# A change to a kernel

A Trainium2 kernel in raw Bass. Each change is traced through the code before it is run; then its result is given, and at the end why.

## The inputs

From the reference program:

~~~python
kernel_name = 'mk_gnn_ffn_d4_gnn_r32_202eb6'
~~~

The reference program's inputs, by name, type and shape:

~~~text
x: float32 [3125, 256]
src: int32 [50000]
dst: int32 [50000]
L0_gnn_W: float32 [256, 256]
L0_gnn_att_src: float32 [4, 64]
L0_gnn_att_dst: float32 [4, 64]
L0_gnn_bias: float32 [256]
L0_ffn_router_w: float32 [8, 256]
L0_ffn_w1: float32 [8, 256, 256]
L0_ffn_b1: float32 [8, 256]
L0_ffn_w2: float32 [8, 256, 256]
L0_ffn_b2: float32 [8, 256]
L1_gnn_W1: float32 [256, 256]
L1_gnn_a1_src: float32 [4, 64]
L1_gnn_a1_dst: float32 [4, 64]
L1_gnn_W2: float32 [256, 256]
L1_gnn_a2_src: float32 [1, 256]
L1_gnn_a2_dst: float32 [1, 256]
L1_ffn_U_i: float32 [256, 256]
L1_ffn_V_i: float32 [256, 256]
L1_ffn_b_i: float32 [256]
L1_ffn_U_f: float32 [256, 256]
L1_ffn_V_f: float32 [256, 256]
L1_ffn_b_f: float32 [256]
L1_ffn_U_c: float32 [256, 256]
L1_ffn_V_c: float32 [256, 256]
L1_ffn_b_c: float32 [256]
L1_ffn_U_o: float32 [256, 256]
L1_ffn_V_o: float32 [256, 256]
L1_ffn_b_o: float32 [256]
L2_gnn_W1: float32 [256, 256]
L2_gnn_b1: float32 [256]
L2_gnn_W2: float32 [256, 256]
L2_gnn_b2: float32 [256]
L2_gnn_W3: float32 [256, 256]
L2_gnn_b3: float32 [256]
L2_ffn_Wr: float32 [256, 8]
L2_ffn_br: float32 [8]
L2_ffn_ln_g: float32 [8, 256]
L2_ffn_ln_b: float32 [8, 256]
L2_ffn_W1: float32 [8, 256, 1024]
L2_ffn_b1: float32 [8, 1024]
L2_ffn_W2: float32 [8, 1024, 256]
L2_ffn_b2: float32 [8, 256]
L3_gnn_W: float32 [256, 256]
L3_ffn_Wg: float32 [256, 8]
L3_ffn_bg: float32 [8]
L3_ffn_W1: float32 [8, 256, 512]
L3_ffn_b1: float32 [8, 512]
L3_ffn_W2: float32 [8, 512, 256]
L3_ffn_b2: float32 [8, 256]
~~~

## The kernel

This version passes the check below. Parts that the changes do not touch are left out, as marked.

~~~python
import concourse.bass as bass
from concourse import mybir
from contextlib import ExitStack, contextmanager
N, E, D = 3125, 50000, 256
P, T = 125, 25
NN = N * N
HUGE = 1.0e30
CAP = 3.0e38
TOL = 2.0 ** -18
EPS = 1e-5
class Unit:
    def __init__(self, sem):
        self.sem, self.count, self.queue = sem, 0, []
class Program:
    NAMES = ("tensor", "vector", "scalar", "gpsimd", "sync")
    def __init__(self, nc, tag, lanes):
        self.nc = nc
        self.units = {n: Unit(nc.alloc_semaphore(f"{tag}_{n}")) for n in self.NAMES}
        self.lanes = [[nc.alloc_semaphore(f"{tag}_dma{i}"), 0] for i in range(lanes)]
    def add(self, name, fn, waits):
        u = self.units[name]
        u.count += 1
        u.queue.append((fn, [w for w in waits if w is not None], u.sem, 1))
        return (u.sem, u.count)
    def pe(self, fn, *waits):
        return self.add("tensor", fn, waits)
    def ve(self, fn, *waits):
        return self.add("vector", fn, waits)
    def se(self, fn, *waits):
        return self.add("scalar", fn, waits)
    def ge(self, fn, *waits):
        return self.add("gpsimd", fn, waits)
    def dma(self, lane, fn, *waits, by="sync"):
        at = self.lanes[lane]
        at[1] += 16
        self.units[by].queue.append((fn, [w for w in waits if w is not None], at[0], 16))
        return (at[0], at[1])
    def hold(self, name, *waits):
        self.units[name].queue.append((None, [w for w in waits if w is not None], None, 0))
    def flush(self):
        nc = self.nc
        with nc.Block() as block:
            for name in self.NAMES:
                queue, self.units[name].queue = self.units[name].queue, []
                def body(e, queue=queue):
                    passed = {}
                    if not queue:
                        e.nop()
                    for fn, waits, sem, by in queue:
                        for s, v in waits:
                            if passed.get(s.num, 0) < v:
                                e.wait_ge(s, v)
                                passed[s.num] = v
                        if fn is not None:
                            fn(e).then_inc(sem, by)
                block_of(block, name)(body)
    def numbers(self):
        nums = [u.sem.num for u in self.units.values()] + [s.num for s, _ in self.lanes]
        assert max(nums) - min(nums) + 1 == len(nums)
        return range(min(nums), max(nums) + 1)
    def rewind(self):
        for u in self.units.values():
            u.count = 0
        for lane in self.lanes:
            lane[1] = 0
def block_of(block, name):
    return {"tensor": block.tensor, "vector": block.vector, "scalar": block.scalar,
            "gpsimd": block.gpsimd, "sync": block.sync}[name]
class Ring:
    def __init__(self, items):
        self.items, self.free, self.at = list(items), [None] * len(items), -1
    def take(self):
        self.at = (self.at + 1) % len(self.items)
        return self.items[self.at], self.free[self.at], self.at
    def give(self, i, mark):
        self.free[i] = mark
def program(nc, a, upto=99, start=0):
    f32, bf16, i32 = mybir.dt.float32, mybir.dt.bfloat16, mybir.dt.int32
    ALU = mybir.AluOpType
    ACT = mybir.ActivationFunctionType
    AX = mybir.AxisListType
    p = Program(nc, "m", 24)
    q = Program(nc, "r", 1)
    top = ExitStack()
    names = [0]
    def sb(ctx, shape, dt=f32):
        names[0] += 1
        return ctx.enter_context(nc.sbuf_tensor(f"sb{names[0]}", shape, dt))
    @contextmanager
    def phase():
        with ExitStack() as ctx:
            yield ctx
            p.flush()
    A1 = nc.dram_tensor("adj", (NN + 128, 1), f32).ap()
    NEG = nc.dram_tensor("neg", (T, P, N), bf16).ap()
    ROWS = [nc.dram_tensor(f"rows{i}", (T * 4, P), f32).ap() for i in range(3)]
    KD = nc.dram_tensor("keys", (P, 400), f32).ap()
    adj = A1[0:NN, :].rearrange("(t p i) o -> t p (i o)", p=P, i=N)
    with top:
        PS = top.enter_context(nc.psum_tensor("ps", [128, 8, 512], f32))
        X = sb(top, [P, T, D])
        ident = sb(top, [128, 128])
        ones = sb(top, [128, 128])
        epsc = sb(top, [128, 1])
        deg = sb(top, [P, T])
        dis0 = sb(top, [P, T])
        dis1 = sb(top, [P, T])
        def bank(i, n=512, rows=128):
            return PS[0:rows, i, 0:n]
        def layernorm(ctx, src, dst, *waits):
            st = sb(ctx, [P, T, 6])
            mv = sb(ctx, [P, T, 2])
            rs = sb(ctx, [P, T, 2])
            for t in range(T):
                m = p.ve(lambda e, t=t: e.bn_stats(st[:, t, :], src[:, t, :]), *waits)
            for t in range(T):
                m = p.ve(lambda e, t=t: e.bn_aggr(mv[:, t, :], st[:, t, :]), m)
            m = p.se(lambda e: e.activation(rs[:, :, 0], mv[:, :, 1], ACT.Sqrt, bias=epsc[0:P, :]), m)
            m = p.ve(lambda e: e.reciprocal(rs[:, :, 1], rs[:, :, 0]), m)
            marks = []
            for t in range(T):
                marks.append(p.ve(lambda e, t=t: e.tensor_scalar(
                    dst[:, t, :], src[:, t, :], mv[:, t, 0:1], rs[:, t, 1:2], ALU.subtract, ALU.mult), m))
            return marks
        turn = [0]
        def evacuate(out, src, *marks):
            turn[0] += 1
            if turn[0] % 2:
                return p.se(lambda e: e.activation(out, src, ACT.Copy), *marks)
            return p.ve(lambda e: e.tensor_copy(out, src), *marks)
        def transposed(src, dst, marks, banks):
            out = []
            for g in range(7):
                ts = range(4 * g, min(4 * g + 4, T))
                both = []
                for h in range(2):
                    b, free, i = banks.take()
                    def go(e, ts=ts, h=h, b=b):
                        for n, t in enumerate(ts):
                            r = e.transpose(PS[:, b, n * P:n * P + P],
                                            src[:, t, h * 128:h * 128 + 128], ident[0:P, 0:P])
                        return r
                    m = p.pe(go, free, marks[ts[-1]])
                    n = len(ts) * P
                    m = evacuate(dst[:, h, 500 * g:500 * g + n], bank(b, n), m)
                    banks.give(i, m)
                    both.append(m)
                out.append(both)
            return out
        def rows_gemm(XT, W, marks, banks, sink, *waits):
            for t0 in range(0, T, 2):
                ts = range(t0, min(t0 + 2, T))
                b, free, i = banks.take()
                def go(e, ts=ts, b=b):
                    for n, t in enumerate(ts):
                        for k in range(2):
                            r = e.matmul(PS[0:P, b, n * D:n * D + D], XT[:, k, t * P:t * P + P],
                                         W[:, k, :], start=k == 0, stop=k == 1)
                    return r
                m = p.pe(go, free, *marks[ts[-1] // 4], *marks[ts[0] // 4], *waits)
                banks.give(i, sink(b, ts, m))
        def small_gemm(XT, W, n, marks, b, free, *waits):
            def go(e):
                for t in range(T):
                    for k in range(2):
                        r = e.matmul(PS[0:P, b, t * n:t * n + n], XT[:, k, t * P:t * P + P],
                                     W[:, k, :], start=k == 0, stop=k == 1)
                return r
            return p.pe(go, free, *[m for ms in marks for m in ms], *waits)
        def broadcast_row(ap, parts):
            return ap.unsqueeze(0).broadcast_to([parts, ap.shape[0]])
        with phase() as ctx:
            z = p.ge(lambda e: e.memset(ident[:, :], 0.0))
            p.ge(lambda e: e.affine_select(out=ident[:, :], in_=ident[:, :], compare_op=ALU.not_equal,
                                           fill=1.0, base=0, pattern=[[-1, 128]], channel_multiplier=1), z)
            p.ge(lambda e: e.memset(ones[:, :], 1.0))
            p.ge(lambda e: e.memset(epsc[:, :], EPS))
            p.hold("sync", p.dma(0, lambda e: e.dma_start(X[:, :, :], a["x"].rearrange("(t p) d -> p t d", p=P))))
        def edges(ctx):
            C, G = 400, 40
            se_, de = sb(ctx, [P, C], i32), sb(ctx, [P, C], i32)
            key = sb(ctx, [P, C])
            R = sb(ctx, [P, P, G])
            Q = sb(ctx, [P, G, P])
            low = sb(ctx, [P, P])
            cnt = sb(ctx, [P, C])
            dup = sb(ctx, [P, C])
            spare = sb(ctx, [P, 1])
            idx = sb(ctx, [P, C], i32)
            zero = sb(ctx, [P, N])
            z = p.ve(lambda e: e.memset(zero[:, :], 0.0))
            for t in range(T):
                zd = p.dma(3, lambda e, t=t: e.dma_start(adj[t], zero[:, :]), z)
            zd = p.dma(3, lambda e: e.dma_start(A1[NN:NN + 125, :], zero[:, 0:1]), z)
            l1 = p.dma(1, lambda e: e.dma_start(se_[:, :], a["src"].rearrange("(p c) -> p c", p=P)))
            l2 = p.dma(2, lambda e: e.dma_start(de[:, :], a["dst"].rearrange("(p c) -> p c", p=P)))
            m1 = p.ge(lambda e: e.memset(low[:, :], 1.0))
            m1 = p.ge(lambda e: e.affine_select(out=low[:, :], in_=low[:, :], compare_op=ALU.is_gt, fill=0.0,
                                                base=0, pattern=[[-1, P]], channel_multiplier=1), m1)
            m2 = p.ge(lambda e: e.iota(spare[:, :], [[0, 1]], base=NN, channel_multiplier=1,
                                       allow_small_or_imprecise_dtypes=True))
            k0 = p.ve(lambda e: e.scalar_tensor_tensor(key[:, :], se_[:, :], float(N), de[:, :],
                                                       ALU.mult, ALU.add), l1, l2)
            kd = p.dma(4, lambda e: e.dma_start(KD, key[:, :]), k0)
            flat = KD.rearrange("p c -> (p c)").unsqueeze(0).broadcast_to([P, P * C])\
                .rearrange("q (f c) -> q f c", c=C)
            read, done = None, None
            for g in range(C // G):
                s = slice(g * G, g * G + G)
                ld = p.dma(5, lambda e, s=s: e.dma_start(R[:, :, :], flat[:, :, s]), kd, read)
                m = p.ve(lambda e, s=s: e.tensor_tensor(
                    Q[:, :, :], R[:, :, :].rearrange("p f c -> p c f"),
                    key[:, s].unsqueeze(2).broadcast_to([P, G, P]), ALU.is_equal), ld, done)
                read = m
                m = p.ve(lambda e, s=s: e.tensor_reduce(cnt[:, s], Q[:, :, :], AX.X, ALU.add), m)
                m = p.ve(lambda e, s=s: e.tensor_tensor(
                    Q[:, :, :], Q[:, :, :], low[:, :].unsqueeze(1).broadcast_to([P, G, P]), ALU.mult), m, m1)
                m = p.ve(lambda e, s=s: e.tensor_reduce(dup[:, s], Q[:, :, :], AX.X, ALU.max), m)
                done = m
            m = p.ve(lambda e: e.tensor_scalar(zero[:, 0:C], key[:, :], spare[:, 0:1], None, ALU.subtract),
                     m, m2, zd)
            m = p.ve(lambda e: e.tensor_scalar(dup[:, :], dup[:, :], -1.0, 1.0, ALU.mult, ALU.add), m)
            m = p.ve(lambda e: e.tensor_tensor(zero[:, 0:C], zero[:, 0:C], dup[:, :], ALU.mult), m)
            m = p.ve(lambda e: e.tensor_scalar(idx[:, :], zero[:, 0:C], spare[:, 0:1], None, ALU.add), m)
            last = zd
            for c in range(C):
                last = p.dma(23, lambda e, c=c: e.indirect_dma_start(
                    A1, bass.IndirectOffsetOnAxis(idx[:, c:c + 1], 0), cnt[:, c:c + 1], None,
                    compute_op=ALU.add), m, last, by="gpsimd")
            p.hold("gpsimd", last)
        with phase() as ctx:
            edges(ctx)
        with phase() as ctx:
            tiles = Ring([sb(ctx, [P, T, P]) for _ in range(2)])
            outs = Ring([sb(ctx, [P, N], bf16) for _ in range(2)])
            banks = Ring(range(8))
            cols = A1[0:NN, :].rearrange("(t p i) o -> p t (i o)", p=P, i=N)
            dp = sb(ctx, [P, T, 7])
            z = p.ve(lambda e: e.memset(dp[:, :, :], 0.0))
            for bk in range(T):
                tile, free, i = tiles.take()
                ld = p.dma(1 + i, lambda e, tile=tile, bk=bk: e.dma_start(
                    tile[:, :, :], cols[:, :, bk * P:bk * P + P]), free)
                o, ofree, oi = outs.take()
                for g in range(7):
                    js = range(4 * g, min(4 * g + 4, T))
                    b, bfree, bi = banks.take()
                    def go(e, js=js, b=b, tile=tile):
                        for n, j in enumerate(js):
                            r = e.transpose(PS[0:P, b, n * P:n * P + P], tile[:, j, :], ident[0:P, 0:P])
                        return r
                    n = len(js) * P
                    last = p.pe(go, ld, bfree)
                    m = p.ve(lambda e, b=b, n=n, g=g, bk=bk: e.tensor_reduce(
                        dp[:, bk, g:g + 1], bank(b, n, P), AX.X, ALU.add), last, z)
                    m = p.ve(lambda e, b=b, n=n, g=g, o=o: e.tensor_scalar(
                        o[:, 500 * g:500 * g + n], bank(b, n, P), 0.0, -HUGE, ALU.is_equal, ALU.mult),
                        ofree)
                    banks.give(bi, m)
                tiles.give(i, last)
                outs.give(oi, p.dma(3 + oi, lambda e, o=o, bk=bk: e.dma_start(NEG[bk], o[:, :]), m, by="scalar"))
            p.hold("scalar", *outs.free)
            m = p.ve(lambda e: e.tensor_reduce(deg[:, :], dp[:, :, :], AX.X, ALU.add), m)
            tmp = sb(ctx, [P, T, 3])
            m1 = p.ve(lambda e: e.tensor_scalar(tmp[:, :, 0], deg[:, :], 1.0, None, ALU.add), m)
            m1 = p.se(lambda e: e.activation(tmp[:, :, 0], tmp[:, :, 0], ACT.Sqrt), m1)
            m1 = p.ve(lambda e: e.reciprocal(dis0[:, :], tmp[:, :, 0]), m1)
            m1 = p.ve(lambda e: e.tensor_scalar(tmp[:, :, 1], deg[:, :], 1.0, None, ALU.max), m1)
            m1 = p.se(lambda e: e.activation(tmp[:, :, 1], tmp[:, :, 1], ACT.Sqrt), m1)
            m1 = p.ve(lambda e: e.reciprocal(tmp[:, :, 1], tmp[:, :, 1]), m1)
            m1 = p.ve(lambda e: e.tensor_scalar(tmp[:, :, 2], deg[:, :], 0.0, None, ALU.is_gt), m1)
            p.ve(lambda e: e.tensor_tensor(dis1[:, :], tmp[:, :, 1], tmp[:, :, 2], ALU.mult), m1)
        def to_rows(ctx, cols, n, ROW, bank_i, lane, *waits):
            k = T * n
            tmp = sb(ctx, [k, P])
            flat = cols.rearrange("p t n -> p (t n)")
            m = p.pe(lambda e: e.transpose(PS[0:k, bank_i, 0:P], flat, ident[0:P, 0:P]), *waits)
            m = p.se(lambda e: e.activation(tmp[:, :], PS[0:k, bank_i, 0:P], ACT.Copy), m)
            return p.dma(lane, lambda e: e.dma_start(ROW[0:k, :], tmp[:, :]), m)
        def from_row(row, ROW, n, h, lane, *waits):
            src = ROW[0:T * n, :].rearrange("(t n) i -> n t i", n=n)[h]
            return p.dma(lane, lambda e: e.dma_start(
                row[:, :].rearrange("p (t i) -> p t i", i=P),
                src.unsqueeze(0).broadcast_to([P, T, P])), *waits)
        def attention(ctx, H, C, HA, SD, loops, finish):
            M = sb(ctx, [P, T, H])
            c1 = sb(ctx, [P, T, H])
            c2 = sb(ctx, [P, T, H])
            s2 = sb(ctx, [P, T, H])
            s8 = sb(ctx, [P, T, H])
            sc = sb(ctx, [P, T, H])
            with ExitStack() as c:
                SR = [sb(c, [P, N]) for _ in range(H)]
                negs = Ring([sb(c, [P, N], bf16) for _ in range(3)])
                junk = Ring([sb(c, [P, N], bf16) for _ in range(2)])
                notI = sb(c, [P, P])
                ni = p.ve(lambda e: e.tensor_scalar(notI[:, :], ident[0:P, 0:P], -1.0, 1.0, ALU.mult, ALU.add))
                m = p.ve(lambda e: e.tensor_copy(sc[:, :, :], SD[:, :, 0:H]))
                m = to_rows(c, sc[:, :, :], H, ROWS[0], 0, 11, m)
                marks = [from_row(SR[h], ROWS[0], H, h, 12 + h, m) for h in range(H)]
                for b in range(T):
                    neg, free, i = negs.take()
                    ld = p.dma(1 + i, lambda e, neg=neg, b=b: e.dma_start(neg[:, :], NEG[b]), free)
                    if loops:
                        ld = p.ve(lambda e, neg=neg, b=b: e.tensor_tensor(
                            neg[:, b * P:b * P + P], neg[:, b * P:b * P + P], notI[:, :], ALU.mult), ld, ni)
                    for h in range(H):
                        j, jfree, ji = junk.take()
                        m = p.ve(lambda e, j=j, neg=neg, h=h, b=b: e.tensor_tensor_reduce(
                            out=j[:, :], in0=neg[:, :], in1=SR[h][:, :], scale=1.0, scalar=-HUGE,
                            op0=ALU.add, op1=ALU.max, accum_out=M[:, b, h:h + 1]), ld, marks[h], jfree)
                        junk.give(ji, m)
                    negs.give(i, m)
                d = SD[:, :, H:2 * H]
                m = p.ve(lambda e: e.tensor_tensor(c1[:, :, :], M[:, :, :], d, ALU.add), m)
                m = p.ve(lambda e: e.scalar_tensor_tensor(M[:, :, :], c1[:, :, :], 0.2, c1[:, :, :],
                                                          ALU.mult, ALU.max), m)
                m = p.ve(lambda e: e.tensor_scalar(c1[:, :, :], d, 0.8, None, ALU.mult), m)
                m = p.ve(lambda e: e.tensor_scalar(s8[:, :, :], SD[:, :, 0:H], 0.8, None, ALU.mult), m)
# ... lines 320 to 323 left out
                r2 = to_rows(c, c2[:, :, :], H, ROWS[2], 2, 17, m)
                p.hold("sync", r1, r2)
                p.flush()
            wide = C > 128
            G = min(H, 2)
            R = [[sb(ctx, [P, N]) for _ in range(2)] for _ in range(G)]
            sets = ([range(0, 7), range(7, 13), range(13, 19), range(19, 25)] if wide else
                    [range(0, 9), range(9, 17), range(17, 25)])
            most = len(sets[0])
            work = Ring([sb(ctx, [P, most * P]) for _ in range(9)])
            ads = Ring([sb(ctx, [P, most * P]) for _ in range(5 if wide else 4)])
            turned = Ring([sb(ctx, [C + 1, most * P]) for _ in range(G)]) if not wide else None
            spare = Ring((6, 7))
            whole = {}
            last = [[None, None] for _ in range(G)]
            added = [[None, None] for _ in range(G)]
            ended = [None] * G
            pending, later = [], []
            count = [0]
            def closing(g, h, tiles, mark):
                if wide:
                    for n, t in enumerate(tiles):
                        s = PS[0:P, n, 0:C + 1].unsqueeze(1)
                        ends = yield from finish(h, t, 1, s, mark)
                        ended[g] = ends
                    return
                OT, free, oi = turned.take()
                marks = []
                for b, (lo, n) in enumerate(pieces(tiles)):
                    marks.append(evacuate(OT[:, lo:lo + n], PS[0:C + 1, 3 * g + b, 0:n], mark, free))
                ended[g] = marks
                yield
                for t0 in range(0, len(tiles), 5):
                    ts = tiles[t0:t0 + 5]
                    b, bfree, bi = spare.take()
                    def go(e, b=b, t0=t0, k=len(ts)):
                        for n in range(k):
                            r = e.transpose(PS[0:P, b, n * (C + 1):(n + 1) * (C + 1)],
                                            OT[:, (t0 + n) * P:(t0 + n + 1) * P], ident[0:C + 1, 0:C + 1])
                        return r
                    m = p.pe(go, bfree, *marks)
                    turned.give(oi, m)
                    yield
                    s = PS[0:P, b, 0:len(ts) * (C + 1)].rearrange("p (t c) -> p t c", c=C + 1)
                    end = yield from finish(h, ts[0], len(ts), s, m)
                    spare.give(bi, end)
                    yield
            def pieces(tiles):
                k = 3 if len(tiles) == 9 else 4
                return [(t * P, k * P) for t in range(0, len(tiles), k)]
            def advance():
                if later and next(later[0], "end") == "end":
                    later.pop(0)
            def second(u):
                h, g, j, tiles, w, wi, ad, ai, ld, first_mark = u
                n = len(tiles) * P
                if loops and j in tiles and ld not in whole:
                    whole[ld] = p.ve(lambda e, at=(j - tiles[0]) * P: e.tensor_tensor(
                        ad[:, at:at + P], ad[:, at:at + P], ident[0:P, 0:P], ALU.add), ld)
                ld = whole.get(ld, ld)
                mk = p.se(lambda e: e.activation(w[:, 0:n], w[:, 0:n], ACT.Exp, bias=s2[:, j, h:h + 1]),
                          first_mark)
                mk = p.ve(lambda e: e.scalar_tensor_tensor(
                    w[:, 0:n], w[:, 0:n], CAP, ad[:, 0:n], ALU.min, ALU.mult), mk, ld)
                masked.setdefault(ai, []).append(mk)
                if g == G - 1:
                    ads.give(ai, masked.pop(ai))
                def go(e):
                    if wide:
                        for n in range(len(tiles)):
                            r = e.matmul(PS[0:P, n, 0:C + 1], w[:, n * P:n * P + P], HA[:, j, h, :],
                                         start=j == 0, stop=j == T - 1)
                    else:
                        for b, (lo, k) in enumerate(pieces(tiles)):
                            r = e.matmul(PS[0:C + 1, 3 * g + b, 0:k], HA[:, j, h, :], w[:, lo:lo + k],
                                         start=j == 0, stop=j == T - 1)
                    return r
# ... lines 401 to 442 left out
        def gat(XTm, banks, ctx, XT, W, WN, AB, H, C, HA, SD):
# ... lines 444 to 450 left out
            b, free, i = banks.take()
            def go(e):
                for k in range(2):
                    for c in range(2):
                        r = e.matmul(PS[:, b, 64 * k:64 * k + 2 * H], wn[:, c, k * 128:k * 128 + 128],
                                     ab[:, c, :], start=c == 0, stop=c == 1)
                return r
# ... lines 458 to 467 left out
            def sink(b, ts, m):
                return evacuate(HA[:, ts[0]:ts[-1] + 1, :, 0:C],
                                bank(b, len(ts) * D, P).rearrange("p (t h c) -> p t h c", h=H, c=C), m)
            rows_gemm(XT, w, XTm, banks, sink, l1)
        def reciprocals(rec, k, s, C, mark):
            m = p.ve(lambda e: e.tensor_scalar(rec[:, 0:k, :], s[:, :, C:C + 1], 1e-16, None, ALU.add), mark)
            m = p.ve(lambda e: e.reciprocal(rec[:, 0:k, :], rec[:, 0:k, :]), m)
            return rec[:, 0:k, :].broadcast_to([P, k, C]), m
        if start < 1 <= upto:
            with phase() as ctx:
                HA = sb(ctx, [P, T, 4, 65])
                SD = sb(ctx, [P, T, 8])
                with ExitStack() as c:
                    XN = sb(c, [P, T, D])
                    XT = sb(c, [128, 2, N])
# ... lines 483 to 492 left out
                bl = p.dma(10, lambda e: e.dma_start(bias[:, :], broadcast_row(a["L0_gnn_bias"], P)))
                def finish(h, t0, k, s, mark):
                    r, m = reciprocals(rec, k, s, 64, mark)
                    end = m = p.ve(lambda e: e.tensor_tensor(o[:, 0:k, :], s[:, :, 0:64], r, ALU.mult), m)
# ... lines 497 to 509 left out
        def routing(ctx, XT, xm, Wr, bias, norm, banks):
            wr = sb(ctx, [128, 2, 8])
            L = sb(ctx, [P, T, 8])
            R = sb(ctx, [P, T, 8])
# ... lines 514 to 531 left out
            iob = io[:, :].unsqueeze(1).broadcast_to([P, T, 8])
            def red(src, op, m):
                return p.ve(lambda e: e.tensor_reduce(s1[:, :, 0], src[:, :, :], AX.X, op), m)
            def tt(out, x, y, op, m, *w):
                return p.ve(lambda e: e.tensor_tensor(out[:, :, :], x[:, :, :] if x is not None else None, y, op),
                            m, *w)
            if norm is not None:
# ... lines 539 to 543 left out
                m = tt(L, L, sx, ALU.mult, m)
            def first(src, out, m):
                m = red(src, ALU.max, m)
                m = tt(K, src, sx, ALU.is_equal, m)
                m = p.ve(lambda e: e.scalar_tensor_tensor(K[:, :, :], K[:, :, :], -8.0, iob, ALU.mult, ALU.add),
                         m, i0)
                m = red(K, ALU.min, m)
                return tt(out, K, sx, ALU.is_equal, m)
# ... lines 552 to 564 left out
        def experts(ctx, XT, xm, Cw, cm, W1, b1, W2, b2, hid, scale, banks1, banks2, xready):
# ... lines 566 to 576 left out
            CT = sb(ctx, [8, N])
            b2s = sb(ctx, [8, D])
            l2 = p.dma(11, lambda e: e.dma_start(b2s[:, :], b2))
            for g in range(7):
                ts = range(4 * g, min(4 * g + 4, T))
                b, free, i = banks1.take()
                def go(e, ts=ts, b=b):
                    for n, t in enumerate(ts):
                        r = e.transpose(PS[0:8, b, n * P:n * P + P], Cw[:, t, :], ident[0:P, 0:P])
                    return r
# ... lines 587 to 591 left out
            for t0 in range(0, T, 2):
                ts = range(t0, min(t0 + 2, T))
                b, free, i = banks2.take()
                def go(e, ts=ts, b=b):
                    for n, t in enumerate(ts):
                        r = e.matmul(PS[0:P, b, n * D:n * D + D], CT[:, t * P:t * P + P], b2s[:, :],
                                     start=True, stop=True)
                    return r
# ... lines 600 to 606 left out
            def load(ex):
                i = ex % 2
                w = used[i]
                loads[ex] = [
                    p.dma(1 + 3 * i, lambda e, i=i, ex=ex: e.dma_start(
                        w1s[i][:, :, :], W1[ex].rearrange("(k p) n -> p k n", p=128)), w),
                    p.dma(2 + 3 * i, lambda e, i=i, ex=ex: e.dma_start(
                        w2s[i][:, :, :], W2[ex].rearrange("(k p) n -> p k n", p=128)), w),
                    p.dma(3 + 3 * i, lambda e, i=i, ex=ex: e.dma_start(b1s[i][:, :], b1[ex]), w)]
            def up(ex, g):
# ... lines 617 to 629 left out
                for c in range(nh):
                    b, free, bi = banks1.take()
                    def go(e, b=b, c=c):
                        for k in range(2):
                            r = e.matmul(bank(b, n), w1s[i][:, k, 128 * c:128 * c + 128], src(k),
                                         start=k == 0, stop=k == 1)
                        return r
# ... lines 637 to 642 left out
                return ht, hi, last
            def down(ex, g, ht, hi, ready):
                nonlocal xlast
                i = ex % 2
                ts = range(4 * g, min(4 * g + 4, T))
                for t0 in range(0, len(ts), 2):
                    pair = ts[t0:t0 + 2]
                    b, free, bi = banks2.take()
                    def go(e, b=b, pair=pair, t0=t0):
                        for n in range(len(pair)):
                            for c in range(nh):
                                r = e.matmul(PS[0:P, b, n * D:n * D + D],
                                             ht[:, c, (t0 + n) * P:(t0 + n) * P + P],
                                             w2s[i][:, c, :], start=c == 0, stop=c == nh - 1)
                        return r
# ... lines 658 to 681 left out
        if start < 2 <= upto:
            with phase() as ctx:
                XT = sb(ctx, [128, 2, N])
                banks = Ring(range(4))
                with ExitStack() as c:
                    XN = sb(c, [P, T, D])
# ... lines 688 to 695 left out
        if start < 3 <= upto:
            with phase() as ctx:
                H1 = sb(ctx, [P, T, D])
                with ExitStack() as c0:
                    HA = sb(c0, [P, T, 4, 65])
                    SD = sb(c0, [P, T, 8])
                    with ExitStack() as c:
                        XN = sb(c, [P, T, D])
                        XT = sb(c, [128, 2, N])
# ... lines 705 to 709 left out
                    rec = sb(c0, [P, 7, 1])
                    def finish(h, t0, k, s, mark):
                        x = H1[:, t0:t0 + k, 64 * h:64 * h + 64]
                        r, m = reciprocals(rec, k, s, 64, mark)
                        end = m = p.ve(lambda e: e.tensor_tensor(x, s[:, :, 0:64], r, ALU.mult), m)
                        yield
                        p.ve(lambda e: e.tensor_scalar(x, x, 0.0, None, ALU.max), m)
                        return end
                    attention(c0, 4, 64, HA, SD, False, finish)
                    p.flush()
                with ExitStack() as c0:
                    HB = sb(c0, [P, T, 1, 257])
                    SD = sb(c0, [P, T, 2])
                    with ExitStack() as c:
                        XT = sb(c, [128, 2, N])
# ... lines 725 to 729 left out
                    o = sb(c0, [P, 1, 256])
                    def finish2(h, t0, k, s, mark):
                        r, m = reciprocals(rec, 1, s, 256, mark)
                        end = m = p.ve(lambda e: e.tensor_tensor(o[:, :, :], s[:, :, 0:256], r, ALU.mult), m)
                        x = X[:, t0:t0 + 1, :]
                        p.ve(lambda e: e.tensor_tensor(x, x, o[:, :, :], ALU.add), m)
                        return [end]
                        yield
                    attention(c0, 1, 256, HB, SD, False, finish2)
                    p.flush()
        if start < 4 <= upto:
            L, NC = 25, 125
            with ExitStack() as ctx:
                XG = sb(ctx, [128, 6, N])
                HS = sb(ctx, [128, 2, N])
                V = sb(ctx, [128, 2, 6, 128])
                with ExitStack() as c:
                    XT = sb(c, [128, 2, N])
                    U = sb(c, [128, 2, 6, 128])
                    bg = sb(c, [128, 6])
                    XN = sb(c, [P, T, D])
# ... lines 751 to 764 left out
                    for g in range(7):
                        n = min(500, N - 500 * g)
                        for m6 in range(6):
                            b, free, i = banks.take()
                            def go(e, b=b, m6=m6, g=g, n=n):
                                for k in range(2):
                                    r = e.matmul(bank(b, n), U[:, k, m6, :], XT[:, k, 500 * g:500 * g + n],
                                                 start=k == 0, stop=k == 1)
                                return r
# ... lines 774 to 793 left out
                with nc.Fori(0, NC):
                    flag = nc.values_load(go_on[0:1, 0:1], min_val=0, max_val=1)
                    nc.all_engine_barrier(sem_only=True)
                    with nc.If(flag == 1):
# ... lines 798 to 800 left out
                        for s in range(L):
# ... lines 802 to 804 left out
                            for b, gates in ((2 * (s % 2), (4, 5)), (2 * (s % 2) + 1, (0, 1, 2, 3))):
                                def go(e, b=b, gates=gates, hprev=hprev):
                                    for n, g6 in enumerate(gates):
                                        for k in range(2):
                                            r = e.matmul(PS[:, b, n * 128:n * 128 + NC], V[:, k, g6, :],
                                                         hprev(k), start=k == 0, stop=k == 1)
                                    return r
# ... lines 812 to 849 left out
                for t0 in range(0, T, 2):
                    ts = range(t0, min(t0 + 2, T))
                    b, free, i = banks.take()
                    def go(e, ts=ts, b=b):
                        for n, t in enumerate(ts):
                            for k in range(2):
                                r = e.transpose(PS[0:P, b, n * D + 128 * k:n * D + 128 * k + 128],
                                                HS[:, k, t * P:t * P + P], ident[:, :])
                        return r
# ... lines 859 to 863 left out
        def convolution(ctx, banks, XT, xm, W, dis, HS, finish):
            w = sb(ctx, [128, 2, D])
            l1 = p.dma(1, lambda e: e.dma_start(w[:, :, :], W.rearrange("(k p) n -> p k n", p=128)))
            def sink(b, ts, m):
                k = len(ts)
                return p.ve(lambda e: e.tensor_tensor(
                    HS[:, ts[0]:ts[0] + k, :], bank(b, k * D, P).rearrange("p (t d) -> p t d", d=D),
                    dis[:, ts[0]:ts[0] + k].unsqueeze(2).broadcast_to([P, k, D]), ALU.mult), m)
# ... lines 872 to 876 left out
            for tiles in (range(0, half), range(half, T)):
                lo, n = tiles[0] * P, len(tiles) * P
                for j in range(T):
                    ad, free, i = ads.take()
                    ld = p.dma(2 + i, lambda e, ad=ad, j=j, lo=lo, n=n: e.dma_start(
                        ad[:, 0:n], adj[j][:, lo:lo + n]), free)
                    def go(e, ad=ad, j=j, tiles=tiles):
                        for n, t in enumerate(tiles):
                            r = e.matmul(PS[0:P, n // 2, (n % 2) * D:(n % 2) * D + D],
                                         ad[:, n * P:n * P + P], HS[:, j, :],
                                         start=(j == 0 and n % 2 == 0), stop=j == T - 1,
                                         skip_group_check=True)
                        return r
# ... lines 890 to 894 left out
        if start < 5 <= upto:
            with phase() as ctx:
                Y = sb(ctx, [P, T, D])
                XT = sb(ctx, [128, 2, N])
                HS = sb(ctx, [P, T, D])
# ... lines 900 to 925 left out
        if start < 6 <= upto:
            with phase() as ctx:
                banks = Ring(range(4))
                XT = sb(ctx, [128, 2, N])
                Cw = sb(ctx, [P, T, 8])
                none = [()] * 7
                with ExitStack() as c0:
                    XN = sb(c0, [P, T, D])
# ... lines 934 to 946 left out
        if start < 7 <= upto:
            with phase() as ctx:
                Y = sb(ctx, [P, T, D])
                XT = sb(ctx, [128, 2, N])
                HS = sb(ctx, [P, T, D])
# ... lines 952 to 955 left out
                def finish3(ts, s, m):
                    k = len(ts)
                    dd = dis1[:, ts[0]:ts[0] + k].unsqueeze(2).broadcast_to([P, k, D])
                    x = X[:, ts[0]:ts[0] + k, :]
                    o, free, i = outs.take()
                    m = end = p.ve(lambda e: e.tensor_tensor(o[:, 0:k, :], s, dd, ALU.mult), m, free)
                    outs.give(i, p.ve(lambda e: e.tensor_tensor(x, x, o[:, 0:k, :], ALU.add), m))
                    return end
                convolution(ctx, banks, XT, xm, a["L3_gnn_W"], dis1, HS, finish3)
        if start < 8 <= upto:
            with phase() as ctx:
                XT = sb(ctx, [128, 2, N])
                banks = Ring(range(4))
                with ExitStack() as c:
                    XN = sb(c, [P, T, D])
# ... lines 971 to 1009 left out
def kernel(**inputs):
# ... lines 1011 to 1015 left out
    for name, v in laid_out(inputs).items():
        arrays[f"in_{name}"] = v
        args[name] = nc.dram_tensor(f"in_{name}", v.shape, _mybir.dt.from_np(v.dtype), kind="ExternalInput").ap()
    args["out"] = nc.dram_tensor("out_0", (3125, 256), _mybir.dt.float32, kind="ExternalOutput").ap()
# ... lines 1020 to 1023 left out
~~~

## The check

Each version is built for the chip and then run in the instruction-level simulator with its race detector on. The run must end, and the outputs must be finite and agree with the reference within bounds. A version can fail by a data race, a semaphore race, a deadlock, NaN or inf, wrong values, a read of memory that it has not written, or a refusal by the build. The simulator fills memory that was never written with NaN and refuses most reads of bytes that still belong to an earlier tile.

## Change 1, to the kernel above

~~~diff
--- before.py
+++ after.py
@@ -8,6 +8,7 @@
 CAP = 3.0e38
 TOL = 2.0 ** -18
 EPS = 1e-5
+W, FOLD, ROWE = 18, 782, 2906
 class Unit:
     def __init__(self, sem):
         self.sem, self.count, self.queue = sem, 0, []
@@ -75,12 +76,13 @@
     def give(self, i, mark):
         self.free[i] = mark
 def program(nc, a, upto=99, start=0):
-    f32, bf16, i32 = mybir.dt.float32, mybir.dt.bfloat16, mybir.dt.int32
+    f32, bf16, i32, f16 = mybir.dt.float32, mybir.dt.bfloat16, mybir.dt.int32, mybir.dt.float16
     ALU = mybir.AluOpType
     ACT = mybir.ActivationFunctionType
     AX = mybir.AxisListType
     p = Program(nc, "m", 24)
     q = Program(nc, "r", 1)
+    fb = Program(nc, "f", 7)
     top = ExitStack()
     names = [0]
     def sb(ctx, shape, dt=f32):
@@ -94,6 +96,7 @@
     A1 = nc.dram_tensor("adj", (NN + 128, 1), f32).ap()
     NEG = nc.dram_tensor("neg", (T, P, N), bf16).ap()
     ROWS = [nc.dram_tensor(f"rows{i}", (T * 4, P), f32).ap() for i in range(3)]
+    EP = nc.dram_tensor("table", (ROWE, W * 4), f32).ap()
     KD = nc.dram_tensor("keys", (P, 400), f32).ap()
     adj = A1[0:NN, :].rearrange("(t p i) o -> t p (i o)", p=P, i=N)
     with top:
@@ -224,13 +227,11 @@
             m = p.ve(lambda e: e.tensor_scalar(idx[:, :], zero[:, 0:C], spare[:, 0:1], None, ALU.add), m)
             last = zd
             for c in range(C):
-                last = p.dma(23, lambda e, c=c: e.indirect_dma_start(
+                last = p.dma(-1, lambda e, c=c: e.indirect_dma_start(
                     A1, bass.IndirectOffsetOnAxis(idx[:, c:c + 1], 0), cnt[:, c:c + 1], None,
                     compute_op=ALU.add), m, last, by="gpsimd")
             p.hold("gpsimd", last)
-        with phase() as ctx:
-            edges(ctx)
-        with phase() as ctx:
+        def masks(ctx):
             tiles = Ring([sb(ctx, [P, T, P]) for _ in range(2)])
             outs = Ring([sb(ctx, [P, N], bf16) for _ in range(2)])
             banks = Ring(range(8))
@@ -260,7 +261,177 @@
                 tiles.give(i, last)
                 outs.give(oi, p.dma(3 + oi, lambda e, o=o, bk=bk: e.dma_start(NEG[bk], o[:, :]), m, by="scalar"))
             p.hold("scalar", *outs.free)
-            m = p.ve(lambda e: e.tensor_reduce(deg[:, :], dp[:, :, :], AX.X, ALU.add), m)
+            p.ve(lambda e: e.tensor_reduce(deg[:, :], dp[:, :, :], AX.X, ALU.add), m)
+        redo = sb(top, [1, 1], i32)
+        flat = EP.rearrange("r c -> (r c)")
+        cols = A1[0:NN, :].rearrange("(t p i) o -> p t (i o)", p=P, i=N)
+        with ExitStack() as ctx:
+            ioN = sb(ctx, [128, N])
+            ioF = sb(ctx, [128, FOLD], f16)
+            at = sb(ctx, [128, T], i32)
+            S = [sb(ctx, [128, FOLD + 2], bf16) for _ in range(8)]
+            with ExitStack() as c:
+                se_, de = sb(c, [P, 400], i32), sb(c, [P, 400], i32)
+                rec = sb(c, [P, 400, 4])
+                sf, df_ = sb(c, [P, 400]), sb(c, [P, 400])
+                ge_ = [sb(c, [P, 400]) for _ in range(3)]
+                below = sb(c, [P, T, 400])
+                cnt = sb(c, [P, T])
+                af = sb(c, [128, T])
+                part = sb(c, [128, 1])
+                pad = sb(c, [16, 577])
+                l1 = p.dma(1, lambda e: e.dma_start(se_[:, :], a["src"].rearrange("(p c) -> p c", p=P)))
+                l2 = p.dma(2, lambda e: e.dma_start(de[:, :], a["dst"].rearrange("(p c) -> p c", p=P)))
+                g0 = p.ge(lambda e: e.iota(ioN[:, :], [[1, N]], base=0, channel_multiplier=0,
+                                           allow_small_or_imprecise_dtypes=True))
+                g1 = p.ge(lambda e: e.iota(part[:, :], [[0, 1]], base=0, channel_multiplier=1,
+                                           allow_small_or_imprecise_dtypes=True))
+                m = p.ve(lambda e: e.memset(pad[:, :], -1.0))
+                zd = p.dma(3, lambda e: e.dma_start(
+                    flat[4 * E:ROWE * W * 4].rearrange("(p c) -> p c", p=16), pad[:, :]), m)
+                for t in S:
+                    m = p.ve(lambda e, t=t: e.memset(t[:, FOLD:FOLD + 1], 1.0))
+                    m = p.ve(lambda e, t=t: e.memset(t[:, FOLD + 1:FOLD + 2], 0.0))
+                m0 = p.ve(lambda e: e.memset(rec[:, :, 3], 0.0))
+                ms = p.ve(lambda e: e.tensor_copy(sf[:, :], se_[:, :]), l1)
+                md = p.ve(lambda e: e.tensor_copy(df_[:, :], de[:, :]), l2)
+                mg = [p.ve(lambda e, k=k: e.tensor_scalar(ge_[k][:, :], sf[:, :], float(FOLD * (k + 1)), None,
+                                                          ALU.is_ge), ms) for k in range(3)]
+                m = ms
+                for k in range(3):
+                    m = p.ve(lambda e, k=k: e.scalar_tensor_tensor(
+                        sf[:, :], ge_[k][:, :], -float(FOLD), sf[:, :], ALU.mult, ALU.add), m, mg[2])
+                w1 = p.ve(lambda e: e.tensor_copy(rec[:, :, 1], sf[:, :]), m)
+                m = p.ve(lambda e: e.tensor_scalar(sf[:, :], ge_[0][:, :], 63.0, 1.0, ALU.mult, ALU.add), w1)
+                m = p.ve(lambda e: e.scalar_tensor_tensor(sf[:, :], ge_[1][:, :], 4032.0, sf[:, :],
+                                                          ALU.mult, ALU.add), m)
+                w2 = p.ve(lambda e: e.scalar_tensor_tensor(rec[:, :, 2], ge_[2][:, :], 258048.0, sf[:, :],
+                                                           ALU.mult, ALU.add), m)
+                w0 = p.ve(lambda e: e.tensor_copy(rec[:, :, 0], df_[:, :]), md)
+                wd = p.dma(4, lambda e: e.dma_start(
+                    flat[0:4 * E].rearrange("(p c) -> p c", p=P),
+                    rec[:, :, :].rearrange("p c k -> p (c k)")), m0, w0, w1, w2)
+                m = p.ve(lambda e: e.tensor_tensor(
+                    below[:, :, :], df_[:, :].unsqueeze(1).broadcast_to([P, T, 400]),
+                    ioN[0:P, 0:T * P].rearrange("p (t i) -> p t i", i=P)[:, :, 0:1].broadcast_to([P, T, 400]),
+                    ALU.is_lt), md, g0)
+                m = p.ve(lambda e: e.tensor_reduce(cnt[:, :], below[:, :, :], AX.X, ALU.add), m)
+                m = p.pe(lambda e: e.matmul(PS[:, 0, 0:T], ones[0:P, :], cnt[:, :], start=True, stop=True), m)
+                m = p.ve(lambda e: e.tensor_scalar(af[:, :], PS[:, 0, 0:T], 1.0 / W, -0.55, ALU.mult, ALU.add), m)
+                m = p.ve(lambda e: e.tensor_scalar(af[:, :], af[:, :], 0.0, None, ALU.max), m)
+                m = p.ve(lambda e: e.tensor_copy(at[:, :], af[:, :]), m)
+                m = p.ve(lambda e: e.tensor_copy(af[:, :], at[:, :]), m)
+                m = p.ve(lambda e: e.tensor_scalar(af[:, :], af[:, :], part[:, 0:1], None, ALU.add), m, g1)
+                p.ve(lambda e: e.tensor_copy(at[:, :], af[:, :]), m)
+                p.ve(lambda e: e.tensor_copy(ioF[:, :], ioN[:, 0:FOLD]), g0)
+                p.hold("sync", zd, wd)
+                p.flush()
+            egs = Ring([sb(ctx, [128, W, 4]) for _ in range(3)])
+            dts = Ring([sb(ctx, [128, W, P], bf16) for _ in range(2)])
+            hots = Ring(S)
+            sums = Ring((0, 2))
+            vis = Ring([sb(ctx, [P, 2, 392], i32) for _ in range(2)])
+            qis = Ring([sb(ctx, [P, FOLD], i32) for _ in range(3)])
+            ats = Ring([sb(ctx, [P, 4 * FOLD]) for _ in range(2)])
+            outs = Ring([sb(ctx, [P, N], bf16) for _ in range(2)])
+            oas = Ring([sb(ctx, [P, T, P]) for _ in range(2)])
+            banks = Ring(range(4, 8))
+            def front(b):
+                eg, free, ei = egs.take()
+                ld = p.dma(-1, lambda e: e.indirect_dma_start(
+                    eg[:, :, :].rearrange("p w k -> p (w k)"), None, EP,
+                    bass.IndirectOffsetOnAxis(at[:, b:b + 1], 0)), *(free or []), by="gpsimd")
+                dt, free, di = dts.take()
+                for w in range(W):
+                    md = p.ge(lambda e, w=w: e.tensor_scalar(
+                        dt[:, w, :], ioN[:, b * P:b * P + P], eg[:, w, 0:1], None, ALU.is_equal), ld, free)
+                bank2, bfree, bi = sums.take()
+                for w in range(W):
+                    hot, hfree, hi = hots.take()
+                    ms = p.ve(lambda e, w=w, hot=hot: e.tensor_scalar(
+                        hot[:, 0:FOLD], ioF[:, :], eg[:, w, 1:2], eg[:, w, 2:3], ALU.is_equal, ALU.mult),
+                        ld, hfree)
+                    def go(e, w=w, hot=hot):
+                        for k in range(2):
+                            r = e.matmul(PS[0:P, bank2 + k, 0:392], dt[:, w, :], hot[:, 392 * k:392 * k + 392],
+                                         start=w == 0, stop=w == W - 1)
+                        return r
+                    m = p.pe(go, ms, md, *((bfree or []) if w == 0 else []))
+                    hots.give(hi, m)
+                egs.give(ei, [ms, md])
+                dts.give(di, m)
+                return b, bank2, bi, m
+            def back(b, bank2, bi, mark):
+                vi, free, vv = vis.take()
+                m1 = p.se(lambda e: e.activation(vi[:, :, :], PS[0:P, bank2:bank2 + 2, 0:392], ACT.Copy),
+                          mark, free)
+                p.ve(lambda e: e.tensor_copy(deg[:, b:b + 1], vi[:, 1, FOLD - 392:FOLD - 391]), m1)
+                sums.give(bi, [m1])
+                A, afree, ai = ats.take()
+                flat_v = vi[:, :, :].rearrange("p a c -> p (a c)")
+                for k in range(4):
+                    qi, free, qq = qis.take()
+                    m = p.ve(lambda e, k=k, qi=qi: e.tensor_scalar(
+                        qi[:, :], flat_v[:, 0:FOLD], 6 * k, 63, ALU.logical_shift_right, ALU.bitwise_and),
+                        m1, free)
+                    mc = p.se(lambda e, k=k, qi=qi: e.activation(
+                        A[:, FOLD * k:FOLD * k + FOLD], qi[:, :], ACT.Copy), m, *(afree or []))
+                    qis.give(qq, mc)
+                vis.give(vv, m)
+                o, free, oi = outs.take()
+                mn = p.ve(lambda e: e.tensor_scalar(o[:, :], A[:, 0:N], 0.0, -HUGE, ALU.is_equal, ALU.mult),
+                          mc, free)
+                outs.give(oi, p.dma(1 + oi, lambda e: e.dma_start(NEG[b], o[:, :]), mn, by="sync"))
+                oa, ofree, ii = oas.take()
+                for g in range(7):
+                    js = range(4 * g, min(4 * g + 4, T))
+                    bk, bfree, bki = banks.take()
+                    def go(e, js=js, bk=bk):
+                        for n, j in enumerate(js):
+                            r = e.transpose(PS[0:P, bk, n * P:n * P + P], A[:, j * P:j * P + P],
+                                            ident[0:P, 0:P])
+                        return r
+                    mt = p.pe(go, mc, bfree)
+                    m = p.se(lambda e, js=js, bk=bk: e.activation(
+                        oa[:, js[0]:js[-1] + 1, :].rearrange("p t i -> p (t i)"),
+                        bank(bk, len(js) * P, P), ACT.Copy), mt, ofree)
+                    banks.give(bki, m)
+                ats.give(ai, [mn, mt])
+                oas.give(ii, p.dma(3 + ii, lambda e: e.dma_start(cols[:, :, b * P:b * P + P], oa[:, :, :]), m,
+                                   by="sync"))
+            before = None
+            for b in range(T):
+                now = front(b)
+                if before:
+                    back(*before)
+                before = now
+            back(*before)
+            p.hold("sync", *outs.free, *oas.free)
+            p.flush()
+            rd = sb(ctx, [P, 2])
+            rr = sb(ctx, [1, 4])
+            m = p.ve(lambda e: e.tensor_reduce(rd[:, 0:1], deg[:, :], AX.X, ALU.add))
+            m = p.ve(lambda e: e.tensor_reduce(rd[:, 1:2], deg[:, :], AX.X, ALU.max), m)
+            def go(e):
+                e.matmul(PS[0:1, 0, 0:2], ones[0:P, 0:1], rd[:, :], start=True, stop=True)
+                return e.transpose(PS[0:1, 1, 0:P], rd[:, 1:2], ident[0:P, 0:P])
+            m = p.pe(go, m)
+            m1 = p.ve(lambda e: e.tensor_scalar(rr[:, 0:1], PS[0:1, 0, 0:1], float(E), None, ALU.not_equal), m)
+            m2 = p.ve(lambda e: e.tensor_reduce(rr[:, 1:2], PS[0:1, 1, 0:P], AX.X, ALU.max), m)
+            m2 = p.ve(lambda e: e.tensor_scalar(rr[:, 2:3], rr[:, 1:2], 63.0, None, ALU.is_gt), m2)
+            p.ve(lambda e: e.tensor_tensor(redo[:, :], rr[:, 0:1], rr[:, 2:3], ALU.max), m1, m2)
+            p.flush()
+        flag = nc.values_load(redo[0:1, 0:1], min_val=0, max_val=1)
+        nc.all_engine_barrier(sem_only=True)
+        with nc.If(flag == 1):
+            main, p = p, fb
+            with phase() as ctx:
+                edges(ctx)
+            with phase() as ctx:
+                masks(ctx)
+            p = main
+        with phase() as ctx:
+            m = None
             tmp = sb(ctx, [P, T, 3])
             m1 = p.ve(lambda e: e.tensor_scalar(tmp[:, :, 0], deg[:, :], 1.0, None, ALU.add), m)
             m1 = p.se(lambda e: e.activation(tmp[:, :, 0], tmp[:, :, 0], ACT.Sqrt), m1)
~~~

### Trace

1. Hunks in order.
- Constants `W, FOLD, ROWE = 18, 782, 2906`, dtype `f16`, a third `Program` `fb` with 7 lanes, and DRAM table `EP` of 2906 x 72 fp32.
- `edges`: the scatter lane 23 becomes lane -1. The mask phase becomes `masks(ctx)`.
- New build part: iotas, src/dst conversion, table write, window starts `at`, `ioF`, and 8 bf16 tiles `S`.
- New main loop, 25 blocks, `front`/`back`: rings egs 3, dts 2, hots 8, sums (banks 0-1 and 2-3), vis 2, qis 3, ats 2, outs 2, oas 2, banks 4-7.
- New check part writes `redo`. `nc.If(flag == 1)` runs `edges` and `masks` on `fb`. The degree phase starts with `m = None`.

2. Table bytes. `flat[0:4 * E]` is 200000 words, which is 125 x 1600, and `rec` has 400 x 4 per partition. The tail 200000:209232 is 9232 words, which is 16 x 577 and matches `pad`. All of EP is written, and `p.hold("sync", zd, wd)` precedes the flush before any gather.

3. Do the DVE steps in the build part order themselves? `ms` waits l1 and the three `mg` wait ms. The `sf` updates wait `m, mg[2]`, and mg[2] is the highest count of the three on a FIFO engine. w1 reads sf, and the overwrite `63.0, 1.0` waits w1. w2 waits m, and w0 waits md. The table DMA waits m0, w0, w1, w2. The `at`/`af` round trip waits on each previous mark, and `part` is covered by g1. Each read has its wait.

4. Are the digits right? src is reduced by 782 for each threshold 782, 1564, 2346. The factor is 1, 1+63=64, 64+4032=4096, 4096+258048=262144. All are powers of two, exact in bf16. Four digits of at most 63 sum to at most 2^24-1, exact in fp32 PSUM. 4 x 782 = 3128 covers 3125. `ioF` holds 0..781, exact in f16.

5. Window starts. `below` compares dst with 125t, since `[:, :, 0:1]` of ioN's rearrangement is 0, 125, ..., 3000. The ones matmul gives the count on all 128 partitions. `ones` was set in the first phase. count/18 - 0.55 becomes n or n-1 under either rounding to nearest or truncation: with fraction 17/18 it is n+0.394. So the start is never late, and the clamp gives 0 for b=0. The largest possible row is about 2777+127=2904, below 2906. The window is 2304 edges against a mean of 2000 per block, minus up to 27.
Does a correct result need sorted dst? Lines of `laid_out` are left out. If an edge is missed, the degree sum differs from 50000 and `ALU.not_equal` sets redo, so the answer falls to the old path.

6. Gather and lane 23. For b=0 the gather needs nothing. The 18 GpSimd `tensor_scalar` wait ld=16 on that same queue before gather 1 can be issued. So one gather is in flight at a time and value 16(b+1) is unambiguous. b=3 reuses slot 0 and waits `[ms, md]` of b=0, the last reader on each engine. Gathered rows are 72 words into [128, 18*4], all 128 partitions.

7. Matmuls. For w=0..7, hots slots are fresh. w=8 waits the PE mark of w=0. Columns 782 and 783 were set to 1 and 0 in the build part and `hot[:, 0:FOLD]` never touches them. The lhsT is [128,125] bf16 and the rhs [128,392] bf16. The output is 392 fp32 in one bank, k=0 and k=1 in separate banks, with start at w=0 in each. Every matmul waits `ms, md`, with md the last GpSimd write. dts slot 0 is rewritten at b=2 after m of b=0.

8. PSUM reuse. front(2) at w=0 waits the ACT mark m1 of b=0, queued in back(0), which comes before front(2). Banks 4-7 serve only the transposes, each waited through bfree. While ACT reads banks 0-1, PE is on 2-3 or 4-7. Reading two banks in one ACT instruction is what the Trainium skill's advanced page states trn2 allows. `deg` comes from `vi[:, 1, 390]`, flat column 782: the ones column.

9. Unpacking. Shift by 0, 6, 12, 18 and mask 63 are both raw-bit operations on int32 in SBUF. The Trainium skill (DVE scalar operands) says shifts and AND are exact there. qis: k=3 waits the ACT copy of k=0, which waits only k=0's DVE write and afree. vis is freed by the k=3 DVE op, later than the deg copy on the same queue. `ats` is freed by `[mn, mt]`, its last DVE and PE readers. `outs`/`oas` are freed by DMAs on lanes 1,2 and 3,4. The next DMA on a lane waits a writer that waited the former DMA, so no lane carries two in flight.

10. Could the queues deadlock? DVE holds the 18 hots of front(b), then back(b-1). PE holds 36 matmuls of b, then the transposes of b-1. ACT's m1(b-1) needs front(b-1) and vis of b-3. Matmuls of b need m1(b-2), from back(b-2), already queued earlier on all engines. The middle trip b=12 repeats this with b-1=11. The last call back(24) waits only on earlier work. No cycle appears.

11. Orientation. Old `key` is src*N+dst, so columns are dst. `cols` over dst tile b gives [src p, t, dst]. New A is [dst, src], NEG[b] takes A[:, 0:N], and the transposed groups fill `oa[:, t, :]`, stored to `cols[:, :, b*P:...]`. Both match. The tail of A1 past NN is unwritten on the fast path, but `adj` stops at NN.

12. Space. Top is near 27 KB, `ctx` 26.7 KB, and the loop rings 864+9000+6272+9384+25024+12500+25000 = 88044 bytes. The total of about 142 KB is far below 208 KiB. The build part adds about 60 KB and is closed before the rings.

13. Closures. `front` and `back` have their own locals, and loop-varying names are bound by defaults. `p` is a cell of `program`, so `main, p = p, fb` redirects `phase`, `edges` and `masks`. fb lane -1 is 6, and other lanes used are 1..5, within 7. `W` reads the global 18 in `front`. fb counts start at 0 and run at most once, and no later wait names them when the branch is skipped.

14. Check part. The matmul writes PS[0:1,0,0:2] and the transpose PS[0:1,1,0:125]. PE completes in order, so the transpose's mark covers both. redo = max of two 0/1 values, converted to int32. The flush ends before `values_load`, which has the same form and barrier as the recurrent phase. The following phase reads deg from a flushed block, and None waits are filtered.

15. Engine legality: GpSimd touches only SBUF, DMA never touches PSUM, and DVE takes at most one PSUM input. GpSimd's `tensor_scalar` with a pointer scalar and bf16 output is new here. The Trainium skill does not say it is refused, which leaves some residual build risk.

16. Weighing: no fault was followed to a failure. The riskiest new access is the packed count in banks 0-3, read by ACT while the next block's matmuls run. It is closed by `sums.give(bi, [m1])` and the w==0 wait. Missed or overfull windows are closed by redo. The forecast is a pass, with leftover doubt on builder rules for the integer immediates and the branch.

Verdict before the run: it passes the check (chance of passing: 82 in 100).

### Result

The version passed the check.

## Why change 1 passed

A near version failed with a data race:

~~~text
PsumBankConflict: PSUM bank conflict (core 0): DVE READ(ps) and the earlier Activation READ(ps) both use PSUM bank 1, partitions 0-31, and nothing orders them: the earlier instruction is Activation instruction #1 and engine DVE is only synchronized with Activation instructions through #0.
Prior Instruction I-3462 : ACT Activation wait:S[m_tensor]>=19 out=[dt.int32@sb38_set:[[784, 125], [1, 784]]] in=[dt.float32@ps_set:[[4096, 125], [512, 2], [1, 392]], 0, 1, 0] func=ActivationFunctionType.Copy  update:S[m_scalar]++1
Current Instruction I-2359 : DVE TensorCopy out=[dt.float32@sb5_set:[[25, 125], [1, 1]]] in=[dt.float32@ps_set+902:[[4096, 125], [1, 1]]]  update:S[m_vector]++1
~~~

From that version to this one:

~~~diff
--- before.py
+++ after.py
@@ -366,7 +366,6 @@
                 m1 = p.se(lambda e: e.activation(vi[:, :, :], PS[0:P, bank2:bank2 + 2, 0:392], ACT.Copy),
                           mark, free)
-                m2 = p.ve(lambda e: e.tensor_copy(deg[:, b:b + 1],
-                                                  PS[0:P, bank2 + 1, FOLD - 392:FOLD - 391]), mark)
-                sums.give(bi, [m1, m2])
+                p.ve(lambda e: e.tensor_copy(deg[:, b:b + 1], vi[:, 1, FOLD - 392:FOLD - 391]), m1)
+                sums.give(bi, [m1])
                 A, afree, ai = ats.take()
                 flat_v = vi[:, :, :].rearrange("p a c -> p (a c)")
~~~

The fragile place is the handover of each block's sums in `back`. The column of ones (flat column 782 of the packed product, from `t[:, FOLD:FOLD + 1]`) sits in bank `bank2 + 1` at offset 390, and both the unpacking and `deg` need data from that bank. This version lets one engine read it: ScalarE copies both banks into `vi`, and VectorE takes `vi[:, 1, FOLD - 392:FOLD - 391]` from SBUF after `m1`. `sums.give(bi, [m1])` then makes the w == 0 matmul two blocks later wait for that sole reader.

The near version read `PS[0:P, bank2 + 1, ...]` on VectorE with only `mark`, the same mark the ScalarE copy waits on. The message shows it: the Activation waits `S[m_tensor]>=19`, that is 1 build matmul plus 18 windows, and reads two banks from offset 0. The TensorCopy reads `ps_set+902`, which is 512 + 390, in bank 1. VectorE had synchronized with Activation only through #0. Giving back `[m1, m2]` protected the later matmuls but not the two readers from each other.

The deciding rule is in the message and in the Trainium skill's PSUM page: two engines on one bank and quadrant must be ordered, reads against reads included.

The trace in hindsight. The forecast was right. Step 8 decided it: it names ScalarE as the reader of the sums banks, takes `deg` from `vi[:, 1, 390]`, and follows m1 to front(2). It never asks whether two readers of one bank could collide, which is the hazard the near run showed. Recounted: 209232 - 200000 = 9232 = 16 x 577; ring bytes 88044; 36 matmuls per block. Step 5 leaves sortedness of dst to `laid_out`, whose lines are left out, and rests on the redo path instead. Step 15's doubt about GpSimd `tensor_scalar` with bf16 output is settled for the build and simulator; no chip run is shown. Whether the `flag == 1` path was taken is not shown.

To carry over. When a change takes a small extra value out of a PSUM bank that another engine is evacuating, check that the two readers are ordered with each other, and not only that each waits for the matmul and precedes the bank's reuse.
